# A change to a kernel

A Trainium2 kernel in raw Bass. Each change is traced through the code before it is run; then its result is given, and at the end why.

## The inputs

From the reference program:

~~~python
kernel_name = 'mk_seq_preln_d4_jaxref_r8_61da82'
~~~

The reference program's inputs, by name, type and shape:

~~~text
L0_attn_x: float32 [4, 512, 128]
L0_attn_Wq: float32 [128, 128]
L0_attn_Wk: float32 [128, 128]
L0_attn_Wv: float32 [256, 128]
L0_attn_Wg: float32 [256, 128]
L0_attn_Wgk1: float32 [32, 128]
L0_attn_Wgk2: float32 [128, 32]
L0_attn_bgk2: float32 [128]
L0_attn_Wout: float32 [128, 256]
L0_attn_rms_w: float32 [64]
L0_ffn_w_gate: float32 [16, 128]
L0_ffn_w1_e: float32 [16, 64, 128]
L0_ffn_w3_e: float32 [16, 64, 128]
L0_ffn_w2_e: float32 [16, 128, 64]
L0_ffn_w1_s: float32 [128, 128]
L0_ffn_w3_s: float32 [128, 128]
L0_ffn_w2_s: float32 [128, 128]
L1_attn_q_a: float32 [16, 128, 64]
L1_attn_q_b: float32 [16, 64, 8]
L1_attn_k_a: float32 [16, 128, 64]
L1_attn_k_b: float32 [16, 64, 8]
L1_attn_v_w: float32 [128, 128]
L1_attn_v_b: float32 [128]
L1_attn_o_w: float32 [128, 128]
L1_attn_o_b: float32 [128]
L1_ffn_up: float32 [8, 256, 128]
L1_ffn_gate: float32 [8, 256, 128]
L1_ffn_down: float32 [8, 128, 256]
L1_ffn_router: float32 [8, 128]
L1_ffn_w_up_s: float32 [256, 128]
L1_ffn_w_gate_s: float32 [256, 128]
L1_ffn_w_down_s: float32 [128, 256]
L2_attn_ln1_g: float32 [128]
L2_attn_ln1_b: float32 [128]
L2_attn_ln2_g: float32 [128]
L2_attn_ln2_b: float32 [128]
L2_attn_ca_sub_w: float32 [2, 384, 128]
L2_attn_ca_Wl_w: float32 [1, 2]
L2_attn_ca_W_w: float32 [384, 128]
L2_attn_ca_B_w: float32 [384, 128]
L2_attn_ca_sub_b: float32 [2, 384]
L2_attn_ca_Wl_b: float32 [1, 2]
L2_attn_ca_W_b: float32 [384]
L2_attn_ca_B_b: float32 [384]
L2_attn_cp_sub_w: float32 [2, 128, 128]
L2_attn_cp_Wl_w: float32 [1, 2]
L2_attn_cp_W_w: float32 [128, 128]
L2_attn_cp_B_w: float32 [128, 128]
L2_attn_cp_sub_b: float32 [2, 128]
L2_attn_cp_Wl_b: float32 [1, 2]
L2_attn_cp_W_b: float32 [128]
L2_attn_cp_B_b: float32 [128]
L2_attn_cf_sub_w: float32 [2, 512, 128]
L2_attn_cf_Wl_w: float32 [1, 2]
L2_attn_cf_W_w: float32 [512, 128]
L2_attn_cf_B_w: float32 [512, 128]
L2_attn_cf_sub_b: float32 [2, 512]
L2_attn_cf_Wl_b: float32 [1, 2]
L2_attn_cf_W_b: float32 [512]
L2_attn_cf_B_b: float32 [512]
L2_attn_cm_sub_w: float32 [2, 128, 512]
L2_attn_cm_Wl_w: float32 [1, 2]
L2_attn_cm_W_w: float32 [128, 512]
L2_attn_cm_B_w: float32 [128, 512]
L2_attn_cm_sub_b: float32 [2, 128]
L2_attn_cm_Wl_b: float32 [1, 2]
L2_attn_cm_W_b: float32 [128]
L2_attn_cm_B_b: float32 [128]
L2_ffn_w1_w: float32 [512, 128]
L2_ffn_w1_s: float32 [512]
L2_ffn_w2_w: float32 [512, 128]
L2_ffn_w2_s: float32 [512]
L2_ffn_h1_w: float32 [512, 512]
L2_ffn_h1_s: float32 [512]
L2_ffn_h2_w: float32 [512, 512]
L2_ffn_h2_s: float32 [512]
L2_ffn_w3_w: float32 [128, 512]
L2_ffn_w3_s: float32 [128]
L3_attn_Wq: float32 [1024, 128]
L3_attn_bq: float32 [1024]
L3_attn_Wk: float32 [1024, 128]
L3_attn_bk: float32 [1024]
L3_attn_Wv: float32 [1024, 128]
L3_attn_bv: float32 [1024]
L3_attn_Wo: float32 [128, 1024]
L3_attn_bo: float32 [128]
L3_ffn_wg: float32 [128, 8]
L3_ffn_w1: float32 [8, 128, 512]
L3_ffn_b1: float32 [8, 512]
L3_ffn_w2: float32 [8, 512, 128]
L3_ffn_b2: float32 [8, 128]
~~~

## The kernel

This version passes the check below. Parts that the changes do not touch are left out, as marked.

~~~python
from contextlib import ExitStack
import concourse.bass as bass
from concourse import mybir
import numpy as np
STAGES = (0, 1, 2, 3, 4, 5, 6, 7)
ALU = mybir.AluOpType
ACT = mybir.ActivationFunctionType
AX = mybir.AxisListType
F32 = mybir.dt.float32
F32R = mybir.dt.float32r
BF16 = mybir.dt.bfloat16
U32 = mybir.dt.uint32
P = 128
B, S, D = 4, 512, 128
TPC = S // P
NT = B * TPC
T = B * S
# ... lines 18 to 31 left out
        self.eng, self.sem, self.base, self.total, self.n = eng, sem, base, total, 0
# ... lines 33 to 38 left out
    def then(self, ins):
        self.did(ins)
        self.wait()
    def end(self):
        assert self.n == self.total, (self.sem, self.n, self.total)
class Shared:
    def __init__(self, nc, ctx, weights, extra):
        self.nc, self.weights, self.extra = nc, weights, extra
        self.x = ctx.enter_context(nc.sbuf_tensor("x_resid", [P, NT, D], F32))
        self.xnT = ctx.enter_context(nc.sbuf_tensor("xnT", [P, T], F32))
        self.ident = ctx.enter_context(nc.sbuf_tensor("ident", [P, P], F32))
# ... lines 50 to 54 left out
        self.wbuf = [ctx.enter_context(nc.sbuf_tensor(f"wbuf{i}", [P, width[i]], F32)) for i in range(2)]
        self.wsem = {s: ctx.enter_context(nc.semaphore(f"weights_loaded_{s}")) for s in weights}
        if 3 in weights:
            self.fields_cleared = ctx.enter_context(nc.semaphore("fields_cleared"))
            self.sorted_put = ctx.enter_context(nc.semaphore("sorted_rows_put"))
            self.sorted_stored = ctx.enter_context(nc.semaphore("sorted_y_stored"))
# ... lines 61 to 66 left out
    def sem(self, name):
        s = self.sems.enter_context(self.nc.semaphore(name))
        self.fresh.append(s)
        return s
# ... lines 71 to 76 left out
        out, at = {}, 0
        for name, rows, n in self.weights[stage][1]:
# ... lines 79 to 81 left out
    def spare(self, ctx, name, stage, n):
        order = list(self.weights)
        at = order.index(stage) + 1
# ... lines 85 to 88 left out
        return ctx.enter_context(self.nc.sbuf_tensor(name, [P, n], F32))[:, :]
    def gen(self, w):
        out, at = {}, 0
# ... lines 92 to 103 left out
        at = order.index(stage) + 1
# ... lines 105 to 107 left out
    def __init__(self, sh, ctx, tag, ps=None, src=None, keep=None, affine=None, split=False):
# ... lines 109 to 111 left out
            self.hi, self.lo = (ctx.enter_context(nc.sbuf_tensor(f"{tag}_xnT_{m}", [P, T], F32R)) for m in ("hi", "lo"))
            self.s_hi, self.s_lo = sh.sem(f"{tag}_xnT_hi_ready"), sh.sem(f"{tag}_xnT_lo_ready")
        self.sh, self.ps, self.keep, self.affine = sh, ps, keep, affine
        self.src = sh.x if src is None else src
        sb = lambda n, shape: ctx.enter_context(nc.sbuf_tensor(f"{tag}_{n}", shape, F32))
        sem = lambda n: sh.sem(f"{tag}_{n}")
# ... lines 118 to 161 left out
        cs = slice(c * S, (c + 1) * S)
# ... lines 163 to 213 left out
class SplitWeights:
    def __init__(self, sh, ctx, tag, pieces):
        self.nc, self.tag, self.pieces, self.parts = sh.nc, tag, pieces, []
        for n, piece in enumerate(pieces):
            self.parts.append([ctx.enter_context(sh.nc.sbuf_tensor(f"{tag}_w{n}_{m}", [P, piece.shape[1]], F32R))
# ... lines 219 to 228 left out
def ranks(nc, st, rank, s, before, gt, eq, parts=(0, 1, 2)):
# ... lines 230 to 251 left out
GLA_LEVELS = (64, 32, 16, 8, 4, 2, 1)
def gated_linear_attention(sh, stage, heads=4, dk=32, dv=64, rank=32, gate_norm=32.0, rms_eps=1e-5):
    nc, w, tag = sh.nc, sh.w(stage), f"s{stage}"
    E, W = heads * dv, P // TPC
# ... lines 256 to 260 left out
        sb = lambda m, shape, dt=F32: ctx.enter_context(nc.sbuf_tensor(f"{tag}_{m}", shape, dt))
        sem = lambda m: sh.sem(f"{tag}_{m}")
        bank = lambda m, n=1: ctx.enter_context(nc.psum_tensor(f"{tag}_{m}", [P, n, S], F32))
# ... lines 264 to 283 left out
        low = [m for m in GLA_LEVELS if m < W]
# ... lines 285 to 300 left out
        s_y, s_x = sem("y_ready"), sem("x_updated")
        place = {64: 0, 32: 256, 16: 384}
# ... lines 303 to 925 left out
def route_groups(nc, st, part, s, comb, before, gt, eq, small, groups=4, top_groups=2, top=4):
# ... lines 927 to 950 left out
        st.then(nc.vector.scalar_tensor_tensor(out=by_group(masked), in0=wide, scalar=-1.0, in1=by_group(masked),
                                               op0=ALU.add, op1=ALU.add))
# ... lines 953 to 955 left out
        st.then(nc.vector.scalar_tensor_tensor(out=masked, in0=rank, scalar=top - 0.5, in1=s,
                                               op0=ALU.is_lt, op1=ALU.mult))
# ... lines 958 to 962 left out
def routed_ffn(sh, stage, n_exp, f_exp, f_shared, score_func, route, part_steps):
# ... lines 964 to 969 left out
    K, LAG, DEEP = 3 * n_exp, 3, 4
    with ExitStack() as ctx:
        sb = lambda n, shape, dt=F32: ctx.enter_context(nc.sbuf_tensor(f"{tag}_{n}", shape, dt))
        sem = lambda n: sh.sem(f"{tag}_{n}")
        bank = lambda n, shape=(P, S), dt=F32: ctx.enter_context(nc.psum_tensor(f"{tag}_{n}", list(shape), dt))
        ps_gate = [bank(f"gate{i}") for i in range(2)]
        ps_up = [bank(f"up{i}") for i in range(2)]
        ps_comb = [bank(f"comb{i}") for i in range(2)]
        ps_yT = bank("yT")
        ps_route = bank("route")
        ps_combT = ps_route[:, 256:512].bitcast(BF16)
        ln = LayerNorm(sh, ctx, tag, [ps_comb[0], ps_yT], split=True)
        UPP = 2 if units % 2 == 0 else 3
# ... lines 983 to 987 left out
        hidden = sb("hidden", [P, DEEP, S])
        hid_hi, hid_lo = (sb(f"hidden_{m}", [P, DEEP, S], F32R) for m in ("hi", "lo"))
        yT = sb("yT_in_sbuf", [P, S])
# ... lines 991 to 999 left out
        before = sb("before", [P, n_exp, n_exp], BF16)
# ... lines 1001 to 1006 left out
        s_up, s_silu = sem("gate_up_ready"), sem("silu_ready")
        s_gated, s_hidden = sem("gated_done"), sem("hidden_ready")
        s_hi, s_lo = sem("hidden_hi_ready"), sem("hidden_lo_ready")
        s_down, s_yT, s_turned, s_x = sem("down_done"), sem("yT_copied"), sem("y_turned"), sem("x_updated")
# ... lines 1011 to 1099 left out
            def down(n):
                c, u = divmod(n, units)
                pe.wait_ge(s_lo, n + 1)
                if n == 0:
                    pe.wait_ge(ln.ready, B)
                if u == 0 and c >= 1:
                    pe.wait_ge(s_yT, c)
                us = slice(u % UPP * P, (u % UPP + 1) * P)
                if c == 0 and u % UPP == 0:
                    pe.wait_ge(split.s_lo, u // UPP * 3 + 3)
                w_hi, w_lo = split.parts[u // UPP * 3 + 2]
                nc.tensor.matmul(ps_yT[:, :], w_hi[:, us], hid_hi[:, n % DEEP, :], start=(u == 0), stop=False)
                nc.tensor.matmul(ps_yT[:, :], w_lo[:, us], hid_hi[:, n % DEEP, :], start=False, stop=False)
                nc.tensor.matmul(ps_yT[:, :], w_hi[:, us], hid_lo[:, n % DEEP, :], start=False,
                                 stop=(u == units - 1)).then_inc(s_down, 1)
            def turn_y(c):
                pe.wait_ge(s_yT, c + 1)
                pe.wait_ge(s_combT, min(c + 2, B))
                for i in range(TPC):
                    last = nc.tensor.transpose(ps_route[:, i * P:(i + 1) * P], yT[:, i * P:(i + 1) * P],
                                               sh.ident[:, :])
                last.then_inc(s_turned, 1)
# ... lines 1122 to 1152 left out
            def high(n):
                act.wait_ge(s_hidden, n + 1)
                if n >= DEEP:
                    act.wait_ge(s_down, n - DEEP + 1)
                nc.scalar.copy(hid_hi[:, n % DEEP, :], hidden[:, n % DEEP, :]).then_inc(s_hi, 1)
            def take_y(c):
                act.wait_ge(s_down, (c + 1) * units)
                if c:
                    act.wait_ge(s_turned, c)
                nc.scalar.copy(yT[:, :], ps_yT[:, :]).then_inc(s_yT, 1)
# ... lines 1163 to 1234 left out
def sorted_ffn(sh, stage, n_exp=8, f_exp=256, f_shared=256):
# ... lines 1236 to 1238 left out
    J, WIDE, RING = SORT_TILES, 3 * f_exp, 6
    EARLY = B - 1
    n_each = n_exp * TPC
    with ExitStack() as ctx:
        sb = lambda m, shape, dt=F32: ctx.enter_context(nc.sbuf_tensor(f"{tag}_{m}", shape, dt))
        sem = lambda m: sh.sem(f"{tag}_{m}")
        bank = lambda m: ctx.enter_context(nc.psum_tensor(f"{tag}_ps_{m}", [P, S], F32))
        ps_t = [bank(f"turned{i}") for i in range(2)]
        ps_gu = [bank(f"gate_up{i}") for i in range(2)]
        ps_h = [bank(f"hidden{i}") for i in range(2)]
        ps_route, ps_y = bank("route"), bank("y")
# ... lines 1250 to 1253 left out
        before = sb("before", [P, n_exp, n_exp])
# ... lines 1255 to 1261 left out
        top, best = sb("top", [P, TPC]), sb("best", [P, TPC])
# ... lines 1263 to 1272 left out
        rows, rowsT = sb("rows", [P, RING, D + 1]), sb("rowsT", [P, 3, P])
        place_i = sb("place_int", [P, J], U32)
# ... lines 1275 to 1277 left out
        back = sb("back", [P, NT, D])
# ... lines 1279 to 1283 left out
        s_up, s_silu, s_hid = sem("shared_gate_up_ready"), sem("shared_silu_ready"), sem("shared_hidden_ready")
        s_sdown, s_x = sem("shared_down_done"), sem("x_updated")
        s_rows = [sem(f"rows_loaded{i}") for i in range(RING)]
        s_turn, s_rowsT, s_gu = sem("rows_transposed"), sem("rowsT_ready"), sem("gate_up_ready")
        s_esilu, s_hide, s_hturn, s_hidT = sem("silu_ready"), sem("hidden_ready"), sem("hidden_transposed"), sem("hiddenT_ready")
        s_down, s_y, s_placed, s_out = sem("down_done"), sem("y_ready"), sem("places_ready"), sh.sorted_stored
# ... lines 1290 to 1293 left out
        def ps_count(c):
# ... lines 1295 to 1345 left out
        def _(pe):
# ... lines 1347 to 1353 left out
            def count(c):
# ... lines 1355 to 1431 left out
            def down(j):
                pe.wait_ge(s_hidT, j + 1)
                if j >= 2:
                    pe.wait_ge(s_y, j - 1)
                else:
                    pe.wait_ge(*((s_idx, B), (s_x, EARLY))[j])
                for f in range(n_f):
                    w_f = w["experts"][:, 2 * f_exp + f * P:]
                    last = nc.tensor.matmul(ps_out[j % 2][:, 0:D], hidT[:, j % 2, f * P:(f + 1) * P],
                                            w_f[:, bass.ds(at[j], D)], start=(f == 0), stop=(f == n_f - 1))
                last.then_inc(s_down, 1)
# ... lines 1443 to 1595 left out
def ternary_ffn(sh, stage, hid=512):
    nc, w, tag = sh.nc, sh.w(stage), f"s{stage}"
    n = hid // P
    with ExitStack() as ctx:
        sb = lambda m, shape, dt=F32: ctx.enter_context(nc.sbuf_tensor(f"{tag}_{m}", shape, dt))
        sem = lambda m: sh.sem(f"{tag}_{m}")
        bank = lambda m, shape=(P, S): ctx.enter_context(nc.psum_tensor(f"{tag}_{m}", list(shape), F32))
        ps_a = [bank(f"a{i}") for i in range(2)]
        ps_b = [bank(f"b{i}") for i in range(2)]
        ps_y = [bank(f"y{i}", (P, TPC, D)) for i in range(2)]
        ps_t = [bank(f"t{i}") for i in range(2)]
# ... lines 1607 to 1615 left out
        s_up, s_silu, s_h0 = sem("gate_up_ready"), sem("silu_ready"), sem("h0_ready")
        s_p1, s_h1, s_p2, s_h2 = sem("h1_summed"), sem("h1_ready"), sem("h2_summed"), sem("h2_ready")
        hi, lo = ([sb(f"h{i}_{m}", [P, n, S], F32R) for i in range(2)] for m in ("hi", "lo"))
        s_hi, s_lo = ([sem(f"h{i}_{m}_ready") for i in range(2)] for m in ("hi", "lo"))
        s_y, s_x = sem("y_summed"), sem("x_updated")
# ... lines 1621 to 1657 left out
        def _(pe):
# ... lines 1659 to 1663 left out
            for c in range(B):
# ... lines 1665 to 1701 left out
                for k in range(n):
                    pe.wait_ge(s_h2, c * n + k + 1)
                    for i in range(TPC):
                        last = nc.tensor.matmul(ps_y[0][:, i, :], h2[:, k, i * P:(i + 1) * P], w3s[:, k, :],
                                                start=(k == 0 and i == 0), stop=(k == n - 1),
                                                skip_group_check=True)
# ... lines 1708 to 1732 left out
        def _(dve):
# ... lines 1734 to 1743 left out
            def high(i, k):
                nc.vector.tensor_copy(hi[i][:, k, :], (h0, h1)[i][:, k, :]).then_inc(s_hi[i], 1)
# ... lines 1746 to 1810 left out
def causal_attention(sh, stage, ctx, ln, probs, p1, p2, po, pm, wst, qk_bias, s_wst, wv, wo, v_bias, o_bias, scale,
                     before_scalar, before_vector, before_tensor, norm_gpsimd, after_norm_gpsimd, hs=None, extra=None, later_scalar=None, out_ready=None):
    nc, tag = sh.nc, f"s{stage}"
    SLOTS = 3
    sb = lambda m, shape, dt=F32: ctx.enter_context(nc.sbuf_tensor(f"{tag}_{m}", shape, dt))
    sem = lambda m: sh.sem(f"{tag}_{m}")
    stacks = [sb("q_stack", [P, SLOTS, S], F32R), sb("k_stack", [P, SLOTS, S], F32R)]
    low = sb("low_rows_hi", [P, 2, S], F32R)
# ... lines 1819 to 1837 left out
    s_oT, s_oTs, s_y, s_x = sem("o_transposed"), sem("oT_in_sbuf"), sem("y_ready"), sem("x_updated")
# ... lines 1839 to 2005 left out
    def _(act):
        before_scalar(act)
        act.wait_ge(s_setup, SETUP)
        for item in plan:
# ... lines 2010 to 2019 left out
            elif item[0] == "exp_done":
# ... lines 2021 to 2029 left out
                else:
                    half = slice((r - 4) * S, (r - 3) * S)
# ... lines 2032 to 2124 left out
def low_rank_attention(sh, stage):
    nc, w, tag = sh.nc, sh.w(stage), f"s{stage}"
    R = 64
    with ExitStack() as ctx:
        bank = lambda m, shape=(P, S): ctx.enter_context(nc.psum_tensor(f"{tag}_{m}", list(shape), F32))
# ... lines 2130 to 2132 left out
        wst = [ctx.enter_context(nc.sbuf_tensor(f"{tag}_w_stacked_{m}", [P, 2, H8, 4, HD8], F32R)) for m in ("hi", "lo")]
        s_zero, s_prod, s_whi, s_wlo = (sh.sem(f"{tag}_{m}") for m in ("w_cleared", "factors_multiplied", "weff_hi_ready",
# ... lines 2135 to 2176 left out
def generated_attention(sh, stage):
    nc, w, tag = sh.nc, sh.w(stage), f"s{stage}"
    width = sum(n for _, n in L2_SEGMENTS)
    with ExitStack() as ctx:
        bank = lambda m, shape=(P, S): ctx.enter_context(nc.psum_tensor(f"{tag}_{m}", list(shape), F32))
        sem = lambda m: sh.sem(f"{tag}_{m}")
# ... lines 2183 to 2187 left out
        s_zero, s_whi, s_wst = sem("w_cleared"), sem("w_stacked_hi_ready"), sem("w_stacked_lo_ready")
# ... lines 2189 to 2192 left out
        wst = [ctx.enter_context(nc.sbuf_tensor(f"{tag}_w_stacked_{m}", [P, 2, H8, 4, HD8], F32R)) for m in ("hi", "lo")]
# ... lines 2194 to 2268 left out
        causal_attention(sh, stage, ctx, ln, probs, p1, p2, po, pm, stacked, cab[:, 0:2 * QUADS], s_wst,
                         ca[:, 2 * D:3 * D], gen["cp_w"], cab[:, 2 * QUADS:2 * QUADS + D], gen["cp_b"], HD8 ** -0.5,
                         tanh_scalar, params_vector, wait_tensor, norms_gpsimd, params_gpsimd, hs=sh.hs,
                         extra=(flat[:, 0:3 * width], sh.extra[stage], s_extra),
                         later_scalar=other_tanh_scalar, out_ready=(s_others, 2))
def generated_mlp(sh, stage, hid=512):
# ... lines 2275 to 2277 left out
    with ExitStack() as ctx:
        sb = lambda m, shape, dt=F32: ctx.enter_context(nc.sbuf_tensor(f"{tag}_{m}", shape, dt))
        sem = lambda m: sh.sem(f"{tag}_{m}")
        bank = lambda m, shape=(P, S): ctx.enter_context(nc.psum_tensor(f"{tag}_{m}", list(shape), F32))
        ps_h = [bank(f"h{i}") for i in range(4)]
        ps_y = [bank(f"y{i}", (P, TPC, D)) for i in range(2)]
        ps_t = [bank(f"t{i}") for i in range(2)]
        ln = LayerNorm(sh, ctx, tag, ps_t, src=sh.hs, affine=(w["ln2_g"], w["ln2_b"]))
        h = sb("h", [P, 4, S])
        s_h, s_gelu, s_y, s_x, s_bias = (sem("h_summed"), sem("h_ready"), sem("y_summed"), sem("x_updated"),
# ... lines 2288 to 2319 left out
        def _(act):
            act.sem_inc(s_gelu, 4)
            ln.copied(act, 0)
            for c in range(B):
                for f in range(n):
                    act.wait_ge(s_h, c * n + f + 1)
                    if f == 0:
                        act.wait_ge(s_y, 1 + c)
# ... lines 2328 to 2332 left out
        def _(dve):
# ... lines 2334 to 2339 left out
            for c in range(B):
                dve.wait_ge(s_bias, c + 1)
                dve.wait_ge(s_y, 1 + c + 1)
# ... lines 2343 to 2347 left out
        sh.hs = ctx.enter_context(nc.sbuf_tensor("hs", [P, NT, D], F32))
# ... lines 2349 to 2374 left out
def full_attention(sh, stage, heads=16, dh=64):
    nc, w, tag = sh.nc, sh.w(stage), f"s{stage}"
    PAIRS, NV = heads // 2, 2 * TPC
    SLOTS = 3
    WEIGHTS = ("wq", "wk", "wv")
    with ExitStack() as ctx:
        sb = lambda m, shape, dt=F32: ctx.enter_context(nc.sbuf_tensor(f"{tag}_{m}", shape, dt))
        sem = lambda m: sh.sem(f"{tag}_{m}")
        bank = lambda m, n=1: ctx.enter_context(nc.psum_tensor(f"{tag}_{m}", [P, n, S], F32))
# ... lines 2384 to 2388 left out
        w_hi, w_lo = ({m: sb(f"{m}_{part}", [P, heads * dh], F32R) for m in WEIGHTS} for part in ("hi", "lo"))
        x_hi, x_lo = (sb(f"xnT_{m}", [P, 2, S], F32R) for m in ("hi", "lo"))
        hi = [sb(f"{m}_hi", [P, SLOTS, S], F32R) for m in "qk"]
        lo = [sb(f"{m}_lo", [P, SLOTS, S], F32R) for m in "qk"]
# ... lines 2393 to 2404 left out
        s_whi, s_wlo = sem("w_hi_ready"), sem("w_lo_ready")
# ... lines 2406 to 2413 left out
        s_y, s_x, s_bias = sem("y_summed"), sem("x_updated"), sem("o_bias_added")
# ... lines 2415 to 2442 left out
        def _(pool):
            def add_bias(c):
# ... lines 2445 to 2447 left out
                nc.gpsimd.tensor_tensor(sh.x[:, ts, :], sh.x[:, ts, :],
                                        bo[:, :].unsqueeze(1).broadcast_to([P, TPC, D]), ALU.add).then_inc(s_bias, 1)
            def low_weights(k):
                m, half = chunks[k]
                at = slice(half * S, (half + 1) * S)
                pool.wait_ge(s_whi, k + 1)
                nc.gpsimd.tensor_tensor(w_lo[m][:, at], w[m][:, at], w_hi[m][:, at].bitcast(F32),
                                        ALU.subtract).then_inc(s_wlo, 1)
# ... lines 2456 to 2463 left out
            pool.wait_ge(s_wlo, len(chunks))
            for g in range(B * PAIRS):
                c, n = divmod(g, PAIRS)
                for half in range(2):
                    if half == 1 and n == 0 and c + 1 < B:
                        ln.rstd_of(pool, c + 1)
                    pool.wait_ge(s_exp, TPC * g + 2 * half + 2)
                    if half == 0 and g:
                        pool.wait_ge(s_acc, g)
                    nc.gpsimd.tensor_tensor(added[half], probs[:, g % 2, 2 * half, :, :],
                                            probs[:, g % 2, 2 * half + 1, :, :], ALU.add).then_inc(s_added, 1)
# ... lines 2475 to 2482 left out
        def _(pe):
# ... lines 2484 to 2493 left out
            for item in plan:
# ... lines 2495 to 2497 left out
                elif what == "proj":
# ... lines 2499 to 2502 left out
                    pe.wait_ge(s_wlo, split_at[m, n * P // S])
# ... lines 2504 to 2506 left out
                elif what == "v":
                    _, c, u = item
                    i, half = divmod(u, 2)
                    ps = odd_bank(item)
                    pe.wait_ge(s_wlo, split_at["wv", half])
                    pe.wait_ge(s_xlo, c + 1)
                    rows, at = slice(i * P, (i + 1) * P), slice(half * S, (half + 1) * S)
                    split_product(ps, (x_hi[:, c % 2, rows], x_lo[:, c % 2, rows]),
                                  (w_hi["wv"][:, at], w_lo["wv"][:, at])).then_inc(s_v, 1)
# ... lines 2516 to 2528 left out
                elif what == "maxT":
# ... lines 2530 to 2532 left out
                    nc.tensor.transpose(ps[:, 0:P], negmax[:, g % 2, :, :].rearrange("p x r -> p (x r)"),
                                        sh.ident[:, :]).then_inc(s_maxT, 1)
# ... lines 2535 to 2579 left out
                elif what == "out":
# ... lines 2581 to 2586 left out
                    last.then_inc(s_y, 1)
        @block.scalar
        def _(act):
            act.wait_ge(sh.wsem[stage], 16)
            for m, half in chunks:
                at = slice(half * S, (half + 1) * S)
                nc.scalar.copy(w_hi[m][:, at], w[m][:, at]).then_inc(s_whi, 1)
            for item in plan:
                what = item[0]
                if what == "ln":
                    c = item[1]
                    act.wait_ge(ln.s_T, c + 1)
                    nc.scalar.copy(x_hi[:, c % 2, :], pj[fills[item] % 2]).then_inc(s_xhi, 1)
# ... lines 2600 to 2614 left out
                elif what == "v":
                    _, c, u = item
                    i, half = divmod(u, 2)
# ... lines 2618 to 2620 left out
                    nc.scalar.copy(v[:, c % 2, i, half * S:(half + 1) * S], pj[fills[item] % 2]).then_inc(s_vs, 1)
# ... lines 2622 to 2629 left out
        def _(dve):
            for item in plan:
# ... lines 2632 to 2634 left out
                elif what == "ln":
                    c = item[1]
                    dve.wait_ge(s_xhi, c + 1)
                    nc.vector.tensor_tensor(x_lo[:, c % 2, :], pj[fills[item] % 2], x_hi[:, c % 2, :].bitcast(F32),
                                            ALU.subtract).then_inc(s_xlo, 1)
                elif what == "scaled":
# ... lines 2641 to 2644 left out
                    if item[1] == 0:
# ... lines 2646 to 2648 left out
                        nc.vector.tensor_copy(pick[:, :], any_of[:, :].broadcast_to([P, P])).then_inc(s_const, 1)
# ... lines 2650 to 2653 left out
                elif what == "proj":
# ... lines 2655 to 2657 left out
                    nc.vector.scalar_tensor_tensor(out=lo[k][:, g % SLOTS, :], in0=pj[fills[item] % 2],
                                                   scalar=w["b" + "qk"[k]][:, n:n + 1],
                                                   in1=hi[k][:, g % SLOTS, :].bitcast(F32),
                                                   op0=ALU.add, op1=ALU.subtract).then_inc(s_lo, 1)
# ... lines 2662 to 2676 left out
                elif what == "norm":
                    g = item[1]
                    c, n = divmod(g, PAIRS)
                    dve.wait_ge(s_pv, g + 1)
                    dve.wait_ge(s_rec, TPC * (g + 1))
                    if c and n == 0:
                        dve.wait_ge(s_y, TPC * c)
                    nc.vector.tensor_tensor(oT[:, n, :], po, recip[:, :], ALU.mult).then_inc(s_norm, 1)
                elif what == "out":
                    _, c, i = item
                    t = c * TPC + i
                    dve.wait_ge(s_y, t + 1)
# ... lines 2689 to 2700 stand in the diff
        sb = lambda m, shape, dt=F32: ctx.enter_context(nc.sbuf_tensor(f"{tag}_{m}", shape, dt))
        sem = lambda m: sh.sem(f"{tag}_{m}")
        bank = lambda m: ctx.enter_context(nc.psum_tensor(f"{tag}_{m}", [P, S], F32))
# ... lines 2704 to 2710 stand in the diff
        xn = sb("xn", [P, NT, ROW])
        ln = LayerNorm(sh, ctx, tag, ps_t, keep=xn[:, :, 0:D])
        token_i = sb("token_int", [P, NT], mybir.dt.int32)
        slot_i = sb("slot_int", [P, n_slot], mybir.dt.int32)
# ... lines 2715 to 2722 stand in the diff
        base = sb("slot_base", [P, n_exp])
        spare_i = sb("spare_int", [P, U], mybir.dt.int32)
        spare = sb("spare", [P, U])
        probs = sb("probs", [P, NT, n_exp])
# ... lines 2727 to 2730 left out
        chosen = sb("chosen", [P, NT, top, n_exp], BF16)
        slot_of = sb("slot_in_expert", [P, NT, top, n_exp])
        run = sb("counts_so_far", [P, top, n_exp])
        limit = sb("slot_limit", [P, n_exp])
        kept, picked = sb("kept", [P, NT, n_exp]), sb("picked", [P, NT, n_exp])
        weighted = sb("weighted", [P, NT, top, n_exp])
        gate = sb("gate", [P, U])
        total = sb("gate_sum", [P, NT])
        valid = sb("valid", [P, U])
# ... lines 2740 to 2752 stand in the diff
        s_logits, s_less, s_exp, s_chosen, s_count = (sem("logits_ready"), sem("logits_less_max"), sem("exp_done"),
                                                      sem("choices_ready"), sem("counts_ready"))
        s_route, s_idx, s_second = sem("route_steps"), sem("first_idx_ready"), sem("second_idx_ready")
        s_put, s_rows, s_turn, s_rowsT = sem("rows_put"), [sem(f"rows_loaded{i}") for i in range(3)], sem("rows_transposed"), sem("rowsT_ready")
        s_up, s_hidden, s_down, s_y = sem("up_done"), sem("hidden_ready"), sem("down_done"), sem("y_ready")
        s_out, s_x = [sem(f"y_stored{i}") for i in range(2)], sem("x_steps")
        s_back = [sem(f"rows_back{i}") for i in range(U // GROUP)]
        groups = [k * B + c for c in range(B) for k in range(top)]
        block = ctx.enter_context(nc.Block())
# ... lines 2762 to 2771 stand in the diff
                    sp.wait_ge(s_turn, e - 2)
                    sp.wait_ge(s_placed, e - 2)
                sp.dma_start(rows[:, e % 3, :, :], disp[e * cap:(e + 1) * cap].rearrange(
                    "(t p) d -> p t d", p=P)).then_inc(s_rows[e % 3], 16)
            for half in s_out:
                sp.wait_ge(half, 16 * n_slot * n_exp // 2)
            for g in groups:
                at = g * GROUP
                sp.dma_start(back[:, at:at + GROUP, :], outs[at * P:(at + GROUP) * P].rearrange(
                    "(t p) d -> p t d", p=P)).then_inc(s_back[g], 16)
        @block.gpsimd
        def _(pool):
# ... lines 2784 to 2787 left out
            nc.gpsimd.iota(spare_i[:, :], pattern=[[P, U]], base=slots, channel_multiplier=1).then_inc(s_const, 1)
            nc.gpsimd.iota(token_i[:, :], pattern=[[P, NT]], base=0, channel_multiplier=1).then_inc(s_number, 1)
            nc.gpsimd.iota(slot_i[:, :], pattern=[[P, n_slot]], base=0, channel_multiplier=1).then_inc(s_number, 1)
# ... lines 2791 to 2797 left out
            def put(u):
                nc.gpsimd.indirect_dma_start(disp, bass.IndirectOffsetOnAxis(ap=idx[:, u:u + 1], axis=0),
# ... lines 2800 to 2805 left out
            pool.wait_ge(s_second, 1)
            for t in range(NT):
                put(NT + t)
            for e in range(n_exp):
# ... lines 2810 to 2816 stand in the diff
            pe.wait_ge(sh.wsem[stage], 16)
            def route(c):
                logits = ps_route[c % 2][:, 0:TPC * n_exp].rearrange("p (t e) -> p t e", t=TPC)
                pe.wait_ge(ln.ready, c + 1)
                if c >= 2:
                    pe.wait_ge(s_less, c - 1)
                for i, t in enumerate(range(c * TPC, (c + 1) * TPC)):
                    last = nc.tensor.matmul(logits[:, i, :], sh.xnT[:, t * P:(t + 1) * P], w["wg"],
                                            start=True, stop=True)
                last.then_inc(s_logits, 1)
            def count(c):
# ... lines 2828 to 2844 left out
            for c in range(1, B):
                ln.turned(pe, c)
                route(c)
                count(c - 1)
            count(B - 1)
            def turn(e):
                pe.wait_ge(s_rows[e % 3], 16 * (e // 3 + 1))
                if e >= 2:
                    pe.wait_ge(s_rowsT, e - 1)
                for i in range(n_slot):
                    last = nc.tensor.transpose(ps_t[e % 2][:, i * P:(i + 1) * P], rows[:, e % 3, i, 0:D], sh.ident[:, :])
                last.then_inc(s_turn, 1)
            def up(e):
                pe.wait_ge(s_rowsT, e + 1)
                for f in range(n_up):
# ... lines 2860 to 2888 stand in the diff
            for c in range(B):
                ln.copied(act, c)
# ... lines 2891 to 2908 stand in the diff
            wide = lambda a: a.unsqueeze(2).broadcast_to([P, a.shape[1], n_exp])
            every = lambda a, n: a.unsqueeze(1).broadcast_to([P, n] + list(a.shape[1:]))
            def less_max(c):
                dve.wait_ge(s_logits, c + 1)
                ts = slice(c * TPC, (c + 1) * TPC)
                logits = ps_route[c % 2][:, 0:TPC * n_exp].rearrange("p (t e) -> p t e", t=TPC)
                st.then(nc.vector.tensor_reduce(stat[:, ts], logits, AX.X, ALU.max))
                nc.vector.tensor_tensor(probs[:, ts, :], logits, wide(stat[:, ts]), ALU.subtract).then_inc(s_less, 1)
            def choose(c):
                ts = slice(c * TPC, (c + 1) * TPC)
# ... lines 2919 to 2951 left out
            for e in range(n_exp):
                nc.vector.memset(base[:, e:e + 1], float(e * cap)).then_inc(s_base, 1)
                nc.vector.memset(run[:, 0, e:e + 1], float(e * cap)).then_inc(s_base, 1)
                nc.vector.memset(limit[:, e:e + 1], float((e + 1) * cap) - 0.5).then_inc(s_base, 1)
# ... lines 2956 to 2979 left out
            keep(slice(0, NT), 1).then_inc(s_second, 1)
            dve.wait_ge(s_second, 1)
            by_choice = lambda a: a.rearrange("p (k t) -> p t k", k=top)
            st.then(nc.vector.tensor_tensor(weighted[:, :, :, :], chosen[:, :, :, :],
                                            probs[:, :, :].unsqueeze(2).broadcast_to([P, NT, top, n_exp]), ALU.mult))
# ... lines 2985 to 2987 left out
            for k in range(top):
# ... lines 2989 to 2992 left out
            st.then(nc.vector.tensor_tensor(slot_first[:, :], run[:, 0, :], base[:, :], ALU.subtract))
            st.end()
            at = Steps(dve, s_place, 0, 2 + n_exp)
            n_first = slot_first[:, :].unsqueeze(2).broadcast_to([P, n_exp, n_slot])
# ... lines 2997 to 3013 stand in the diff
                    dve.wait_ge(s_back[u // GROUP], 16)
                if u >= NT:
                    dve.wait_ge(s_x, n - GROUP + 1)
                nc.vector.scalar_tensor_tensor(out=sh.x[:, u % NT, :], in0=back[:, u, :], scalar=gate[:, u:u + 1],
                                               in1=sh.x[:, u % NT, :], op0=ALU.mult, op1=ALU.add).then_inc(s_x, 1)
ROUTE_DISPATCH_STEPS = 96
def program(nc, x_in, weights, extra, out):
    with ExitStack() as ctx:
        sh = Shared(nc, ctx, weights, extra)
        sem = lambda n: ctx.enter_context(nc.semaphore(n))
        s_x, s_zero, s_id, s_half, s_out = (sem("x_loaded"), sem("ident_cleared"), sem("ident_made"),
# ... lines 3025 to 3041 left out
        for stage in weights:
            RUN[stage](sh, stage)
            sh.stage_over()
        with nc.Block() as block:
            @block.sync
            def _(sp):
                for c in range(B):
                    sp.dma_start(out[c].rearrange("(t p) d -> p t d", p=P),
                                 sh.x[:, c * TPC:(c + 1) * TPC, :]).then_inc(s_out, 16)
                sp.wait_ge(s_out, 16 * B)
# ... lines 3052 to 3075 left out
def _rows(v):
    import numpy as np
    return np.broadcast_to(v.reshape(1, -1), (P, v.size))
def _layout(stage, a):
    import numpy as np
    cat = lambda *parts: np.concatenate(parts, axis=1)
# ... lines 3082 to 3085 left out
    if stage == 1:
        down = cat(_fold(_t(a["w2_s"])), _fold(a["w2_e"].transpose(0, 2, 1).reshape(-1, D)))
# ... lines 3088 to 3098 left out
    if stage == 4:
# ... lines 3100 to 3110 left out
        mix = cat(*[_rows(a[f"{m}_Wl_{p}"]) for m in ("ca", "cp", "cf", "cm") for p in "wb"])
        return [("sub0", column("0")), ("a", mix)] + \
            [(f"ln{i}_{p}", _col(a[f"ln{i}_{p}"])) for i in (1, 2) for p in "gb"] + \
            [("extra", cat(column("1"), column("W"), column("B")))]
    if stage == 6:
        return [("wq", _t(a["Wq"])), ("wk", _t(a["Wk"])), ("wv", _t(a["Wv"])),
                ("wo", _fold(_t(a["Wo"]))), ("bq", _col(a["bq"])), ("bk", _col(a["bk"])),
# ... lines 3118 to 3125 stand in the diff
                ("w2_s", _col(a["w2_s"])), ("h1_s", _col(a["h1_s"])), ("h2_s", _col(a["h2_s"])),
                ("w3_s", _rows(a["w3_s"]))]
_NAMES = ["L0_attn", "L0_ffn", "L1_attn", "L1_ffn", "L2_attn", "L2_ffn", "L3_attn", "L3_ffn"]
def kernel(**inputs):
# ... lines 3130 to 3133 left out
    arrays, weights = {"x_in": np.ascontiguousarray(inputs["L0_attn_x"])}, {}
    x_in = nc.dram_tensor("x_in", [B, S, D], F32, kind="ExternalInput").ap()
    extra = {}
    for stage in STAGES:
# ... lines 3138 to 3140 left out
        if parts[-1][0] == "extra":
            late = np.ascontiguousarray(parts.pop()[1])
            arrays[f"extra{stage}"] = late
            extra[stage] = nc.dram_tensor(f"extra{stage}", list(late.shape), F32, kind="ExternalInput").ap()
        packed = np.zeros((P, sum(v.shape[1] for _, v in parts)), np.float32)
        at, table = 0, []
# ... lines 3147 to 3151 left out
        weights[stage] = (nc.dram_tensor(f"w{stage}", list(packed.shape), F32, kind="ExternalInput").ap(), table)
# ... lines 3153 to 3155 left out
~~~

## The check

Each version is built for the chip and then run in the instruction-level simulator with its race detector on. The run must end, and the outputs must be finite and agree with the reference within bounds. A version can fail by a data race, a semaphore race, a deadlock, NaN or inf, wrong values, a read of memory that it has not written, or a refusal by the build. The simulator fills memory that was never written with NaN and refuses most reads of bytes that still belong to an earlier tile.

## Change 1, to the kernel above

~~~diff
--- before.py
+++ after.py
@@ -2689,12 +2689,12 @@
                     dve.wait_ge(s_bias, c + 1)
                     nc.vector.tensor_tensor(sh.x[:, t, :], sh.x[:, t, :], pj[fills[item] % 2][:, 0:D],
                                             ALU.add).then_inc(s_x, 1)
-def dispatched_ffn(sh, stage, n_exp=8, hid=512, top=2):
+def dispatched_ffn(sh, stage, n_exp=8, f_all=512, top=2):
     nc, w, tag = sh.nc, sh.w(stage), f"s{stage}"
     cap = top * (-(-T // n_exp))
     slots = n_exp * cap
     U = top * NT
-    n_up, n_slot = hid // P, cap // P
+    n_up, n_slot = f_all // P, cap // P
     assert cap == S
     GROUP, K16 = 4, top * n_exp
     with ExitStack() as ctx:
@@ -2704,7 +2704,8 @@
         ps_t = [bank(f"turned{i}") for i in range(2)]
         ps_up = [bank(f"up{i}") for i in range(2)]
         ps_y = [bank(f"y{i}") for i in range(2)]
-        ps_route, ps_count = [bank("route"), ps_up[0]], [bank("count"), ps_up[1]]
+        ps_turned_y = [bank("route"), bank("count")]
+        ps_route, ps_count = [ps_turned_y[0], ps_up[0]], [ps_turned_y[1], ps_up[1]]
         ROW = D + 1
         disp, outs = sh.disp, sh.outs
         assert slots == SLOTS7
@@ -2715,8 +2716,8 @@
         slot = sb("slot", [P, n_slot])
         slot_first = sb("first_slots", [P, n_exp])
         second = sb("second_choice", [P, n_exp, n_slot])
-        place = sb("place", [P, 2, n_slot])
-        place_i = sb("place_int", [P, 2, n_slot], U32)
+        place = sb("place", [P, 4, n_slot])
+        place_i = sb("place_int", [P, 4, n_slot], U32)
         tri = sb("tri", [P, P], BF16)
         ones = sb("ones", [P, P], BF16)
         before = sb("before", [P, n_exp, n_exp])
@@ -2740,13 +2741,26 @@
         where = sb("where", [P, U])
         idx = sb("idx", [P, U], U32)
         rows = sb("rows", [P, 3, n_slot, ROW])
-        rowsT = sb("rowsT", [P, 2, S])
-        hidden = sb("hidden", [P, 2, n_up, S])
+        DEEP = 2 * n_up
+        rowsT = [sb(f"rowsT_{m}", [P, 2, S], F32R) for m in ("hi", "lo")]
+        hidden = sb("hidden", [P, 2, S])
+        hid = [sb(f"hidden_{m}", [P, DEEP, S], F32R) for m in ("hi", "lo")]
+        yT = sb("yT", [P, S])
         y = sb("y", [P, 2, n_slot, D])
-        back = sb("back", [P, U, D])
-        w1, w2 = sb("w1", [P, n_exp * hid]), sb("w2", [P, n_exp * hid])
-        b2 = sb("b2", [P, n_exp * D])
-        s_w1, s_w2 = sem("w1_loaded"), sem("w2_b2_loaded")
+        w_cols = n_exp * f_all
+        w_lo, w_hi = sb("w_lo", [P, 2 * w_cols], F32R), sb("w_hi", [P, 2 * w_cols], F32R)
+        w_chunks = 2 * w_cols // S
+        own = sh.weights[stage][0].shape[1]
+        whole = [sh.wbuf[(list(sh.weights).index(stage) + 1) % 2][:, 0:w_cols],
+                 sh.wbuf[list(sh.weights).index(stage) % 2][:, own:own + w_cols]]
+        back = whole[1].rearrange("p (u d) -> p u d", d=D)
+        def whole_chunk(k):
+            half, at = divmod(k * S, w_cols)
+            return whole[half][:, at:at + S]
+        s_w = [sem("w1_loaded"), sem("w2_loaded")]
+        s_whi, s_wlo = sem("w_hi_ready"), sem("w_lo_ready")
+        s_rhi, s_hhi, s_hlo, s_yT, s_yturn = (sem("rowsT_hi_ready"), sem("hidden_hi_ready"), sem("hidden_lo_ready"),
+                                              sem("yT_ready"), sem("y_transposed"))
         s_const = sem("constants_made")
         s_number, s_place, s_placed = sem("numbers_made"), sem("place_steps"), sem("places_ready")
         s_before, s_base = sem("before_made"), sem("base_made")
@@ -2762,10 +2776,9 @@
         @block.sync
         def _(sp):
             sh.load_next(sp, stage)
-            n = n_exp * hid
-            sp.dma_start(w1[:, :], sh.extra[stage][:, 0:n]).then_inc(s_w1, 16)
-            sp.dma_start(w2[:, :], sh.extra[stage][:, n:2 * n]).then_inc(s_w2, 16)
-            sp.dma_start(b2[:, :], sh.extra[stage][:, 2 * n:]).then_inc(s_w2, 16)
+            for k in range(2):
+                sp.dma_start(whole[k],
+                             sh.extra[stage][:, k * w_cols:(k + 1) * w_cols]).then_inc(s_w[k], 16)
             sp.wait_ge(s_put, 16 * U)
             for e in range(n_exp):
                 if e >= 3:
@@ -2810,7 +2823,7 @@
                 pool.wait_ge(s_placed, e + 1)
                 pool.wait_ge(s_y, e + 1)
                 for i in range(n_slot):
-                    nc.gpsimd.indirect_dma_start(outs, bass.IndirectOffsetOnAxis(ap=place_i[:, e % 2, i:i + 1], axis=0),
+                    nc.gpsimd.indirect_dma_start(outs, bass.IndirectOffsetOnAxis(ap=place_i[:, e % 4, i:i + 1], axis=0),
                                                  y[:, e % 2, i, :], None).then_inc(s_out[e % 2], 16)
         @block.tensor
         def _(pe):
@@ -2860,29 +2873,42 @@
                     m = e * n_up + f
                     if m >= 2:
                         pe.wait_ge(s_hidden, m - 1)
-                    nc.tensor.matmul(ps_up[m % 2][:, :], w1[:, m * P:(m + 1) * P], rowsT[:, e % 2, :],
-                                     start=True, stop=True).then_inc(s_up, 1)
+                    at = slice(m * P, (m + 1) * P)
+                    nc.tensor.matmul(ps_up[m % 2][:, :], w_hi[:, at], rowsT[0][:, e % 2, :], start=True, stop=False)
+                    nc.tensor.matmul(ps_up[m % 2][:, :], w_lo[:, at], rowsT[0][:, e % 2, :], start=False, stop=False)
+                    nc.tensor.matmul(ps_up[m % 2][:, :], w_hi[:, at], rowsT[1][:, e % 2, :], start=False,
+                                     stop=True).then_inc(s_up, 1)
             def down(e):
-                pe.wait_ge(s_hidden, (e + 1) * n_up)
+                if e >= 2:
+                    pe.wait_ge(s_yT, e - 1)
+                for f in range(n_up):
+                    m = e * n_up + f
+                    pe.wait_ge(s_hlo, m + 1)
+                    at = slice(w_cols + m * P, w_cols + (m + 1) * P)
+                    nc.tensor.matmul(ps_y[e % 2][:, :], w_hi[:, at], hid[0][:, m % DEEP, :], start=(f == 0), stop=False)
+                    nc.tensor.matmul(ps_y[e % 2][:, :], w_lo[:, at], hid[0][:, m % DEEP, :], start=False, stop=False)
+                    last = nc.tensor.matmul(ps_y[e % 2][:, :], w_hi[:, at], hid[1][:, m % DEEP, :], start=False,
+                                            stop=(f == n_up - 1))
+                last.then_inc(s_down, 1)
+            def turn_y(e):
+                pe.wait_ge(s_yT, e + 1)
                 if e >= 2:
                     pe.wait_ge(s_y, e - 1)
                 for i in range(n_slot):
-                    for f in range(n_up):
-                        m = e * n_up + f
-                        last = nc.tensor.matmul(ps_y[e % 2][:, i * P:(i + 1) * P], hidden[:, e % 2, f, i * P:(i + 1) * P],
-                                                w2[:, m * D:(m + 1) * D], start=(f == 0 and i == 0),
-                                                stop=(f == n_up - 1), skip_group_check=True)
-                last.then_inc(s_down, 1)
+                    last = nc.tensor.transpose(ps_turned_y[e % 2][:, i * P:(i + 1) * P], yT[:, i * P:(i + 1) * P],
+                                               sh.ident[:, :])
+                last.then_inc(s_yturn, 1)
             turn(0)
-            pe.wait_ge(s_w1, 16)
-            pe.wait_ge(s_w2, 32)
-            for e in range(n_exp):
-                up(e)
+            pe.wait_ge(s_wlo, w_chunks)
+            for e in range(n_exp + 2):
+                if e < n_exp:
+                    up(e)
                 if e + 1 < n_exp:
                     turn(e + 1)
-                if e >= 1:
+                if e >= 2:
+                    turn_y(e - 2)
+                if 1 <= e <= n_exp:
                     down(e - 1)
-            down(n_exp - 1)
         @block.scalar
         def _(act):
             act.wait_ge(sh.wsem[stage], 16)
@@ -2891,18 +2917,31 @@
                 act.wait_ge(s_less, c + 1)
                 mine = probs[:, c * TPC:(c + 1) * TPC, :]
                 nc.scalar.activation(mine, mine, ACT.Exp).then_inc(s_exp, 1)
-            for e in range(n_exp):
+            for k in range(w_chunks):
+                act.wait_ge(s_w[2 * k // w_chunks], 16)
+                nc.scalar.copy(w_hi[:, k * S:(k + 1) * S], whole_chunk(k)).then_inc(s_whi, 1)
+            def rows_high(e):
                 act.wait_ge(s_turn, e + 1)
                 if e >= 2:
                     act.wait_ge(s_up, (e - 1) * n_up)
-                nc.scalar.copy(rowsT[:, e % 2, :], ps_t[e % 2][:, :]).then_inc(s_rowsT, 1)
+                nc.scalar.copy(rowsT[0][:, e % 2, :], ps_t[e % 2][:, :]).then_inc(s_rhi, 1)
+            def high(m):
+                if m >= DEEP:
+                    act.wait_ge(s_down, (m - DEEP) // n_up + 1)
+                act.wait_ge(s_hidden, m + 1)
+                nc.scalar.copy(hid[0][:, m % DEEP, :], hidden[:, m % 2, :]).then_inc(s_hhi, 1)
+            rows_high(0)
+            for e in range(n_exp):
                 for f in range(n_up):
                     m = e * n_up + f
                     act.wait_ge(s_up, m + 1)
-                    if e >= 2 and f == 0:
-                        act.wait_ge(s_down, e - 1)
-                    nc.scalar.activation(hidden[:, e % 2, f, :], ps_up[m % 2][:, :], ACT.Relu,
+                    if m >= 2:
+                        act.wait_ge(s_hlo, m - 1)
+                    nc.scalar.activation(hidden[:, m % 2, :], ps_up[m % 2][:, :], ACT.Relu,
                                          bias=w["b1"][:, m:m + 1]).then_inc(s_hidden, 1)
+                    if f == n_up - 1 and e + 1 < n_exp:
+                        rows_high(e + 1)
+                    high(m)
         @block.vector
         def _(dve):
             st = Steps(dve, s_route, 0, ROUTE_DISPATCH_STEPS)
@@ -2997,17 +3036,50 @@
             at.then(nc.vector.tensor_tensor(second[:, :, :], slot[:, :].unsqueeze(1).broadcast_to([P, n_exp, n_slot]),
                                             n_first, ALU.is_ge))
             at.then(nc.vector.tensor_scalar(second[:, :, :], second[:, :, :], float(T), None, ALU.mult))
-            dve.wait_ge(s_w2, 32)
-            for e in range(n_exp):
+            for k in range(w_chunks):
+                dve.wait_ge(s_whi, k + 1)
+                cs = slice(k * S, (k + 1) * S)
+                nc.vector.tensor_tensor(w_lo[:, cs], whole_chunk(k), w_hi[:, cs].bitcast(F32),
+                                        ALU.subtract).then_inc(s_wlo, 1)
+            def rows_low(e):
+                dve.wait_ge(s_rhi, e + 1)
+                nc.vector.tensor_tensor(rowsT[1][:, e % 2, :], ps_t[e % 2][:, :], rowsT[0][:, e % 2, :].bitcast(F32),
+                                        ALU.subtract).then_inc(s_rowsT, 1)
+            def low(m):
+                dve.wait_ge(s_hhi, m + 1)
+                nc.vector.tensor_tensor(hid[1][:, m % DEEP, :], hidden[:, m % 2, :], hid[0][:, m % DEEP, :].bitcast(F32),
+                                        ALU.subtract).then_inc(s_hlo, 1)
+            def place_of(e):
                 dve.wait_ge(s_rows[e % 3], 16 * (e // 3 + 1))
+                if e >= 4:
+                    dve.wait_ge(s_out[e % 2], 16 * n_slot * (e // 2 - 1))
+                at.then(nc.vector.tensor_tensor(place[:, e % 4, :], rows[:, e % 3, :, D], second[:, e, :], ALU.add))
+                nc.vector.tensor_copy(place_i[:, e % 4, :], place[:, e % 4, :]).then_inc(s_placed, 1)
+            def take_yT(e):
+                dve.wait_ge(s_down, e + 1)
+                if e:
+                    dve.wait_ge(s_yturn, e)
+                nc.vector.tensor_scalar(yT[:, :], ps_y[e % 2][:, :], w["b2"][:, e:e + 1], None,
+                                        ALU.add).then_inc(s_yT, 1)
+            def take_y(e):
+                dve.wait_ge(s_yturn, e + 1)
                 if e >= 2:
                     dve.wait_ge(s_out[e % 2], 16 * n_slot * (e // 2))
-                at.then(nc.vector.tensor_tensor(place[:, e % 2, :], rows[:, e % 3, :, D], second[:, e, :], ALU.add))
-                nc.vector.tensor_copy(place_i[:, e % 2, :], place[:, e % 2, :]).then_inc(s_placed, 1)
-                dve.wait_ge(s_down, e + 1)
-                nc.vector.tensor_tensor(y[:, e % 2, :, :], ps_y[e % 2][:, :].rearrange("p (t d) -> p t d", t=n_slot),
-                                        b2[:, e * D:(e + 1) * D].unsqueeze(1).broadcast_to([P, n_slot, D]),
-                                        ALU.add).then_inc(s_y, 1)
+                nc.vector.tensor_copy(y[:, e % 2, :, :], ps_turned_y[e % 2][:, :].rearrange(
+                    "p (t d) -> p t d", t=n_slot)).then_inc(s_y, 1)
+            rows_low(0)
+            for e in range(n_exp + 2):
+                if e < n_exp:
+                    place_of(e)
+                    for f in range(n_up - 1):
+                        low(e * n_up + f)
+                    if e + 1 < n_exp:
+                        rows_low(e + 1)
+                    low(e * n_up + n_up - 1)
+                if e >= 2:
+                    take_y(e - 2)
+                if 1 <= e <= n_exp:
+                    take_yT(e - 1)
             at.end()
             for n, u in enumerate(g * GROUP + i for g in groups for i in range(GROUP)):
                 if u % GROUP == 0:
@@ -3118,8 +3190,8 @@
                 ("bv", _col(a["bv"])), ("bo", _rows(a["bo"]))]
     if stage == 7:
         down = a["w2"].reshape(8, 4, P, D).transpose(2, 0, 1, 3).reshape(P, -1)
-        return [("wg", a["wg"]), ("b1", a["b1"].reshape(-1, P).T),
-                ("extra", cat(a["w1"].transpose(1, 0, 2).reshape(D, -1), down, _rows(a["b2"])))]
+        return [("wg", a["wg"]), ("b1", a["b1"].reshape(-1, P).T), ("b2", a["b2"].T),
+                ("extra", cat(a["w1"].transpose(1, 0, 2).reshape(D, -1), down))]
     if stage == 5:
         return [("w1", _t(a["w1_w"])), ("w2", _t(a["w2_w"])), ("h1", _fold(_t(a["h1_w"]))),
                 ("h2", _fold(_t(a["h2_w"]))), ("w3", _fold(_t(a["w3_w"]))), ("w1_s", _col(a["w1_s"])),
~~~

### Trace

1. Hunks in order.
- Signature: `hid` becomes `f_all`, so `hid` can name a list; `n_up = 4`, `n_slot = 4`, `cap = 512`, `U = 32`, `NT = 16`.
- PSUM: `ps_turned_y` names the banks "route" and "count"; `ps_route` and `ps_count` keep the same members.
- `place`, `place_i`: 2 slots become 4.
- Buffers: `rowsT`, `hid` as hi/lo F32R pairs; `hidden` [P,2,S]; `yT`; `w_lo`, `w_hi` F32R of 8192 columns; `w1`, `w2`, `b2`, `back` removed; `whole` aliases both `sh.wbuf` halves; `back` aliases `whole[1]`. New semaphores.
- Sync: two loads into `whole`.
- Pool: `place_i[:, e % 4]`.
- PE: three-term `up` and `down`, new `turn_y`, two extra trips.
- Scalar: weight highs, `rows_high`, `high`, ReLU into `hidden`.
- Vector: weight lows, `rows_low`, `low`, `place_of`, `take_yT`, `take_y`.
- Layout: `b2` moves into the packed weights as columns.

2. Names and shapes. `w_cols = 8*512 = 4096`, `w_chunks = 16`. `b2.T` is [128, 8], so `w["b2"][:, e:e+1]` is one value per output feature; `yT` has features on partitions, which fits. `extra` is w1 (4096) plus down (8*4*128 = 4096), read as two 4096-column slices. `own` is the packed width: wg 8 + b1 32 + b2 8 = 48, if `a["wg"]` is [D, 8].

3. Do the aliased `wbuf` regions exist and are they free? `whole[0]` is `wbuf[(index+1) % 2][:, 0:4096]`. With stage 7 last, index 7, this is `wbuf[0]`, which holds even stages; stage 6 has wq, wk, wv of 1024 columns each, and wo folded 1024, so at least 4096 columns. `whole[1]` is `wbuf[1][:, 48:4144]`. Odd stages use this buffer; stage 1 holds gate, up and down weights for experts. For stage 3, `WIDE = 3*256` times 8 experts gives 6144 columns of experts alone. So `width[1]` exceeds 4144, given that width is the maximum over stages of a parity; the defining lines are left out.

4. Who still uses `wbuf[0]` when stage 7 starts? Stage 6 is complete at its Block, and `sh.load_next(sp, 7)` has no next stage. `wbuf[1]` columns 48 on: stage 7's load writes only its own 48 columns, during stage 6. Stage 5's weights are done by then. `spare` could place another stage's scratch in these buffers, but nothing printed has `dispatched_ffn` calling it. Whether the buffers of unprinted lines 2727 to 2730 use it cannot be seen; the diff's changed lines do not.

5. Space, SBUF. Removed per partition: `rowsT` 4096 B, `hidden` 2*4*512*4 = 16384, `back` 32*128*4 = 16384, `w1`+`w2` 32768, `b2` 4096: total 73728. Added: `rowsT` pair 8192, `hidden` 4096, `hid` pair 2*8*2048 = 32768, `yT` 2048, `w_lo`+`w_hi` 65536, place 2*2*4*4 = 64: total 112704. Growth is 38976 B. The resident part: `x_resid` 8192, `xnT` 8192, ident 512, the two `wbuf`, perhaps `hs` within stages 4-5. Stage 7 itself: `xn` 16*129*4 = 8256, `rows` 3*4*129*4 = 6192, `y` 4096, routing buffers: `weighted`, `slot_of` 1024 each, `chosen` 512, `probs`, `kept`, `picked` 512 each, small ones; LayerNorm scratch. New buffers about 112.6 KB, so about 135 to 140 KB plus the 17 KB resident, plus `wbuf`. `wbuf[1]` at stage 3 is at least 6144 columns, 24.6 KB plus shared 3*256 columns, about 28 KB; `wbuf[0]` at least 16.4 KB, about 17 to 20 KB. The sum is about 112.7+8.3+6.2+4.1+7+17+28+18 = 201 KB against 208 KiB = 213 KB. Stage 1's width is hidden, so the total cannot be formed exactly; the choice to alias `wbuf` suggests tightness, but no overflow follows.

6. F32R matmul legality. Inputs written by ScalarE copies and VectorE subtractions into F32R tiles, as in `routed_ffn`. Reads back use `.bitcast(F32)`. Both operands are F32R in `up` (`w_hi`, `rowsT[0]`), also in `down`. The moving width is 512. VectorE subtractions read at most one PSUM tensor: `rows_low` has `ps_t` plus SBUF. That is legal.

7. Weight split. ScalarE waits `s_w[2*k//16]`: k 0..7 on `s_w[0]`, 8..15 on `s_w[1]`; each is incremented by one DMA to 16. `whole_chunk(8)`: `divmod(4096, 4096)` is (1, 0), right. VectorE waits `s_whi >= k+1`, then raises `s_wlo`. PE waits `s_wlo >= 16`, which covers both sets, since each low follows its high.
`back` is loaded over `whole[1]` after `s_out` halves reach `16*4*8//2 = 256` each. All scatter steps follow `s_y = 8`, which follows PE's downs, after `s_wlo = 16`, so chunk reads on both engines precede. This closes: a full chain orders the DMA after ScalarE's last chunk read and VectorE's.

8. PE order. turn(0); e=0: up(0), turn(1). e=1: up(1), turn(2), down(0). e=2: up(2), turn(3), turn_y(0), down(1). ... e=7: up(7), turn_y(5), down(6). e=8: turn_y(6), down(7). e=9: turn_y(7).
ScalarE: rows_high(0); per e: relu and high for f=0..3, with rows_high(e+1) between relu(3) and high(3).
VectorE: rows_low(0); per e: place_of(e), low 0..2, rows_low(e+1), low 3, take_y(e-2), take_yT(e-1).

9. First trips for deadlock. up(0): m=0,1 free after `s_rowsT = 1`; m=2 waits `s_hidden >= 1`, satisfied by relu(0). relu(2) waits `s_hlo >= 1`; low(0) needs `s_hhi >= 1`, from high(0), queued before. place_of(0) waits the rows DMA, already needed by turn(0). Then rows_high(1) waits `s_turn >= 2`; turn(1) waits rows DMA 1 and no `s_rowsT` (e<2). It follows up(0), which needs `s_hidden >= 2`. Fine. rows_low(1) waits `s_rhi >= 2`: emitted before high(3), and VectorE's low(3) comes after. Consistent.
e=1: up(1) waits `s_rowsT >= 2`. turn(2) waits `s_rowsT >= 1` and DMA 2. down(0) waits `s_hlo` 1..4. ScalarE in e=1: relu(4) waits `s_hlo >= 3`; rows_high(2) waits `s_turn >= 3` and `s_up >= 4`. VectorE e=1: place_of(1), lows 4..6, rows_low(2), low 7, take_yT(0) waits `s_down >= 1`. PE issues down(0) after turn(2). No cycle.
e=2: up(2) waits `s_rowsT >= 3`; turn(3) waits DMA 3, where sync waits `s_turn >= 1` and `s_placed >= 1`. turn_y(0) waits `s_yT >= 1`. ScalarE high(8) waits `s_down >= 1`. VectorE take_y(0) waits `s_yturn >= 1`; take_yT(1) waits `s_down >= 2`, `s_yturn >= 1`.

10. Middle trip e=4. VectorE place_of(4) waits `s_out[0] >= 16*4*1 = 64`: scatter 0 complete, needing `s_y >= 1`, done in trip 2, and `s_placed >= 1`. place_of(4) also waits DMA rows 4, needing `s_turn >= 2`, `s_placed >= 2`. take_y(2) in trip 4 waits `s_out[0] >= 64`. place_of(5) waits `s_out[1] >= 64`: needs take_y(1), trip 3. place_of(6): `s_out[0] >= 128`: scatter 2, take_y(2), trip 4. Good.
PE turn(e+1) at e=4 waits DMA 5, needing `s_placed >= 3`. Good. Does high(m) at m=32-8... m=16 waits `s_down >= 3-1 = 2`: (16-8)//4+1 = 3. down(2) is issued at trip 3 of PE, before up(4). m=16 needs up(4) anyway. m=8 needs down(0), issued in trip 1. Good.

11. PSUM hazards. `ps_y[e%2]` in down(e) waits `s_yT >= e-1`: take_yT(e-2) is done. `ps_turned_y[e%2]` in turn_y(e) waits `s_y >= e-1`. First use of the route bank: `ps_route[0]`'s last reader is `less_max(2)` on VectorE; ScalarE waits `s_less` for every chunk before the copies that raise `s_whi`, VectorE waits `s_whi` before it raises `s_wlo`, and PE waits `s_wlo >= 16` before turn_y(0). Closed. `ps_up[0/1]` double as route/count: PE up(0) follows `s_wlo = 16`, itself after VectorE's routing. ScalarE and PE on `ps_up[m%2]`: up(m) waits `s_hidden >= m-1`, relu(m-2) done. `ps_t[e%2]`: turn(e) waits `s_rowsT >= e-1`, meaning rows_low(e-2), itself after rows_high. Closed, including ScalarE/VectorE collisions: rows_low follows `s_rhi`.

12. SBUF hazards. `hidden[m%2]`: relu(m) waits `s_hlo >= m-1`: low(m-2) done, and low followed high(m-2). `rowsT[0][e%2]`: rows_high(e) waits `s_up >= (e-1)*4`: up(e-2) done. `rowsT[1]` written by rows_low(e) after `s_rhi >= e+1`, hence after it too. `hid[1]` slot reuse follows `s_hhi`, whose high waited `s_down`. `yT`: take_yT(e) waits `s_yturn >= e`: turn_y(e-1) read finished. `y[e%2]`: `s_out` target 64*(e//2). `place_i[e%4]`: scatter of e-4 is `16*4*((e-4)//2+1) = 64*(e//2-1)`, equal to the code. `place[e%4]` WAR against its earlier cast on the same engine: the cast's `s_placed` was awaited by pool, whose `s_out` is awaited. At e>=4 closed.

13. Is `s_out[e%2]` a semaphore race from several in-flight DMAs? Take_y(4), e=4, wait 128: scatter 4 needs take_y(4) itself, so only scatters 0 and 2 can have incremented. place_of(4), wait 64 at trip 4: scatter 2 needs `s_y >= 3`, from take_y(2), later on the same VectorE queue. So only scatter 0 contributes.14. Bias ordering. `take_yT` reads `w["b2"]`, loaded under `sh.wsem[stage]`. PE and ScalarE both wait for it at their tops, and VectorE reaches `take_yT` after `s_down`, so the load is ordered through PE. `Steps` for `s_place` expects `2 + n_exp = 10`: two before the loop, eight `at.then` in `place_of`. That agrees.

15. Values. `down` puts features on partitions: the stationary `w_hi[:, w_cols + m*P...]` is [hidden, D], matching the `(p, e, f, d)` layout. `turn_y` transposes each 128-column block back to tokens, so `y[:, e%2, i, :]` is as before. The dropped lo*lo term is small. `start=(f == 0)` on whole-bank outputs leaves one accumulation group per bank at a time, so the `first_mm` clearing that the Trainium skill's PSUM page describes harms no other group.

16. Last trips: e=8 gives take_y(6) waiting `s_yturn >= 7` and `s_out[0] >= 192`; PE issues turn_y(6) then down(7). take_yT(7) waits `s_down >= 8` and `s_yturn >= 7`. At e=9 turn_y(7) waits `s_yT >= 8` and `s_y >= 6`, then take_y(7) gives `s_y = 8`. Both `s_out` halves reach 256.

17. No fault follows from the printed lines. The riskiest new access is `back` loaded over `whole[1]`; it closes by `sp.wait_ge(half, 16 * n_slot * n_exp // 2)`, which lies behind the weight split. The residual doubt is SBUF space and the hidden `wbuf` widths. The forecast is a pass.

Verdict before the run: it passes the check (chance of passing: 77 in 100).

### Result

The version passed the check. It also gave the right result on a Trainium2 chip.

## Why change 1 passed

A near version deadlocked:

~~~text
DeadlockException: Deadlock detected!
simulate(): machine quiescent with 14 timeline(s) still parked — deadlock:
  Core 0: DVE waits for PL, PL waits for DVE.
  Core 0: DVE is stuck at I-19953 (TensorTensor, kernel.py:3056): s7_y_stored0 (Sem188) is 0 and must be >= 64. PL I-18763 (DMACopy, kernel.py:2826) would add 16, but comes 1 instruction after I-18762, where PL is stuck; 15 more instructions would add to it.
  Core 0: PL is stuck at I-18762 (RegisterMove, just before kernel.py:2826): s7_y_ready (Sem187) is 0 and must be >= 
~~~

From that version to this one:

~~~diff
--- before.py
+++ after.py
@@ -2717,6 +2717,6 @@
         slot_first = sb("first_slots", [P, n_exp])
         second = sb("second_choice", [P, n_exp, n_slot])
-        place = sb("place", [P, 2, n_slot])
-        place_i = sb("place_int", [P, 2, n_slot], U32)
+        place = sb("place", [P, 4, n_slot])
+        place_i = sb("place_int", [P, 4, n_slot], U32)
         tri = sb("tri", [P, P], BF16)
         ones = sb("ones", [P, P], BF16)
@@ -2824,5 +2824,5 @@
                 pool.wait_ge(s_y, e + 1)
                 for i in range(n_slot):
-                    nc.gpsimd.indirect_dma_start(outs, bass.IndirectOffsetOnAxis(ap=place_i[:, e % 2, i:i + 1], axis=0),
+                    nc.gpsimd.indirect_dma_start(outs, bass.IndirectOffsetOnAxis(ap=place_i[:, e % 4, i:i + 1], axis=0),
                                                  y[:, e % 2, i, :], None).then_inc(s_out[e % 2], 16)
         @block.tensor
@@ -3052,8 +3052,8 @@
             def place_of(e):
                 dve.wait_ge(s_rows[e % 3], 16 * (e // 3 + 1))
-                if e >= 2:
-                    dve.wait_ge(s_out[e % 2], 16 * n_slot * (e // 2))
-                at.then(nc.vector.tensor_tensor(place[:, e % 2, :], rows[:, e % 3, :, D], second[:, e, :], ALU.add))
-                nc.vector.tensor_copy(place_i[:, e % 2, :], place[:, e % 2, :]).then_inc(s_placed, 1)
+                if e >= 4:
+                    dve.wait_ge(s_out[e % 2], 16 * n_slot * (e // 2 - 1))
+                at.then(nc.vector.tensor_tensor(place[:, e % 4, :], rows[:, e % 3, :, D], second[:, e, :], ALU.add))
+                nc.vector.tensor_copy(place_i[:, e % 4, :], place[:, e % 4, :]).then_inc(s_placed, 1)
             def take_yT(e):
                 dve.wait_ge(s_down, e + 1)
@@ -3064,4 +3064,6 @@
             def take_y(e):
                 dve.wait_ge(s_yturn, e + 1)
+                if e >= 2:
+                    dve.wait_ge(s_out[e % 2], 16 * n_slot * (e // 2))
                 nc.vector.tensor_copy(y[:, e % 2, :, :], ps_turned_y[e % 2][:, :].rearrange(
                     "p (t d) -> p t d", t=n_slot)).then_inc(s_y, 1)
~~~

The easiest place to break is VectorE's own order. In trip e it issues `place_of(e)` first and `take_y(e - 2)` later, and only `take_y` raises `s_y`. Pool's scatter e waits `pool.wait_ge(s_y, e + 1)` and then adds 4 × 16 = 64 to `s_out[e % 2]`.

In the near version `place` had two slots, so `place_of(2)` waited for `s_out[0] >= 64`, which is scatter 0. Scatter 0 needs `take_y(0)`, which stands behind `place_of(2)` in the same trip. The message shows this: DVE is stuck at a TensorTensor because `s7_y_stored0` is 0 and must be at least 64, while PL is stuck because `s7_y_ready` is 0.

Here `place` and `place_i` have four slots, and `if e >= 4:` waits for `16 * n_slot * (e // 2 - 1)`. So `place_of(4)` needs scatter 0, whose `take_y(0)` was issued in trip 2. In general `place_of(e)` needs scatter e-4, whose `take_y` came in trip e-2.

The two-slot `y` still needs scatter e-2 finished before reuse. That wait now stands in `take_y`, and its `take_y(e - 2)` was issued two trips earlier. The deciding rule comes from the code: a wait must not need an increment queued behind it on its own engine.

The trace in hindsight. The forecast was right. Step 10 decided it: it ties `place_of(4)` to scatter 0 and to `take_y(0)`, issued in trip 2; step 12 checks the four-slot reuse. These two statements are false. Step 7: "All scatter steps follow `s_y = 8`"; scatter e waits only for `s_y >= e + 1`, and only scatter 7 needs 8, though both halves at 256 do need it. Step 10: "`s_down >= 3-1 = 2`" for m=16; the value is 3, as its next clause computes. Steps 3 to 5 rested on left-out lines for the `wbuf` widths, `load_next` and the space total; the pass settles that the space fits and that the aliased slices are usable in this kernel.

To carry over. When a loop is software-pipelined so that a buffer's consumer is fed by a step delayed by two trips, check each slot-reuse wait against the position, in the same engine's queue, of the step that leads to its increment; the buffer needs enough slots for that delay.
